# A change to a kernel

A Trainium2 kernel in raw Bass. Each change is traced through the code before it is run; then its result is given, and at the end why.

## The inputs

The reference program's inputs, by name, type and shape:

~~~text
x: float32 [2, 2048, 512]
ctx_1024: float32 [2, 77, 512]
L0_attn_W_in: float32 [1552, 512]
L0_attn_conv_w: float32 [1536, 4]
L0_attn_conv_b: float32 [1536]
L0_attn_A_param: float32 [16]
L0_attn_dt_bias: float32 [16]
L0_attn_W_out: float32 [512, 512]
L0_xattn_q_w: float32 [512, 512]
L0_xattn_q_b: float32 [512]
L0_xattn_k_w: float32 [512, 512]
L0_xattn_k_b: float32 [512]
L0_xattn_v_w: float32 [512, 512]
L0_xattn_v_b: float32 [512]
L0_xattn_o_w: float32 [512, 512]
L0_xattn_o_b: float32 [512]
L0_ffn_slot_query: float32 [1, 16, 512]
L0_ffn_d_Wq: float32 [512, 512]
L0_ffn_d_Wk: float32 [512, 512]
L0_ffn_d_Wv: float32 [512, 512]
L0_ffn_d_Wo: float32 [512, 512]
L0_ffn_d_bq: float32 [512]
L0_ffn_d_bk: float32 [512]
L0_ffn_d_bv: float32 [512]
L0_ffn_d_bo: float32 [512]
L0_ffn_c_Wq: float32 [512, 512]
L0_ffn_c_Wk: float32 [512, 512]
L0_ffn_c_Wv: float32 [512, 512]
L0_ffn_c_Wo: float32 [512, 512]
L0_ffn_c_bq: float32 [512]
L0_ffn_c_bk: float32 [512]
L0_ffn_c_bv: float32 [512]
L0_ffn_c_bo: float32 [512]
L0_ffn_e_ln_g: float32 [16, 512]
L0_ffn_e_ln_b: float32 [16, 512]
L0_ffn_e_W1: float32 [16, 512, 2048]
L0_ffn_e_b1: float32 [16, 2048]
L0_ffn_e_Wg: float32 [16, 512, 2048]
L0_ffn_e_bg: float32 [16, 2048]
L0_ffn_e_W2: float32 [16, 2048, 512]
L0_ffn_e_b2: float32 [16, 512]
~~~

## The kernel

This version passes the check below. Parts that the changes do not touch are left out, as marked.

~~~python
from contextlib import ExitStack
import concourse.bass as bass
import concourse.mybir as mybir
F32 = mybir.dt.float32
ALU = mybir.AluOpType
ACT = mybir.ActivationFunctionType
AX = mybir.AxisListType
P = 128
BATCH, SEQ, D = 2, 2048, 512
TOKENS = BATCH * SEQ
TILES = TOKENS // P
CHUNKS = SEQ // P
KC = D // P
# ... lines 14 to 32 left out
FQ = F // 4
# ... lines 34 to 48 left out
class Stage:
# ... lines 50 to 72 left out
    def sems(self, *names):
        return {n: self.sem(n) for n in names}
# ... lines 75 to 98 left out
MIXER_SEMS = ("zeros", "halo_zeros", "proj_done", "proj_out", "halo_done", "tap_done", "conv_step", "convCB", "prod_done", "convX_step", "convX",
# ... lines 100 to 105 left out
def project_pair(nc, pe, hold, q, bank):
# ... lines 107 to 110 left out
    for i, m in enumerate(PAIRS[q % NP]):
# ... lines 112 to 115 left out
def take_pair(nc, act, hold, q, bank):
# ... lines 117 to 127 left out
    for i in range(2):
        last = nc.scalar.activation(conv[:, m0 + i, :], bank[:, i * BT:(i + 1) * BT], ACT.Identity, bias=convb[:, m0 + i:m0 + i + 1], scale=taps[:, m0 + i, HALO:TAPS])
# ... lines 130 to 144 left out
def add_taps(nc, pool, hold, q):
# ... lines 146 to 148 left out
    pool.wait_ge(s["proj_out"], q + 1)
    pool.wait_ge(s["prod_done"], n)
    for k in range(HALO):
        if k:
            pool.wait_ge(s["convX_step"], 2 * (n - 1) + k)
        last = nc.gpsimd.tensor_tensor(conv, conv, product[:, k, :, :], ALU.add)
        last.then_inc(s["convX_step"] if k < HALO - 1 else s["convX"], 1)
def convolve(nc, dve, hold, q):
    s, b, taps = hold["mix"], q // NP, hold["taps"]
    m0, n = PAIRS[q % NP][0], cb_pairs(q)
    proj, conv = hold["proj"][b % 2], hold["conv"][b % 2]
    dve.wait_ge(s["proj_out"], q + 1)
    dve.wait_ge(s["halo_done"], halo_steps(q))
    if b == 0:
        dve.wait_ge(s["halo_zeros"], 1)
    for k in range(HALO):
        if k:
            dve.wait_ge(s["conv_step"], 2 * (n - 1) + k)
        for i in range(2):
            last = nc.vector.scalar_tensor_tensor(conv[:, m0 + i, :], proj[:, m0 + i, k:k + BT], taps[:, m0 + i, k:k + 1],
                                                  conv[:, m0 + i, :], ALU.mult, ALU.add)
        last.then_inc(s["conv_step"] if k < HALO - 1 else s["convCB"], 1)
def tables_stage(nc, io, hold):
    with Stage(nc, "tab", hold["arena"], PROJ0_AT) as st:
        wdt = st.sb("wdt", [P, KC, HD])
        xblk = [st.sb(f"xblk{i}", [P, SEQ]) for i in range(3)]
        bias = st.sb("bias", [P, 1])
        apar = st.sb("apar", [P, 1])
        zabs = st.sb("zabs", [P, BATCH, 512])
        zrelu = st.sb("zrelu", [P, BATCH, 512])
        zexp = zln = zabs
        arow = zrelu
        atok = st.sb("atok", [P, BATCH, CHUNKS, HEADS])
        carry = st.sb("carry", [P, BATCH, CHUNKS, HEADS])
        carry2 = st.sb("carry2", [P, BATCH, CHUNKS, HEADS])
        cum = st.sb("cum", [P, BATCH, CHUNKS, HEADS])
        neg = st.sb("neg", [P, BATCH, CHUNKS, HEADS])
        pos = st.sb("pos", [P, BATCH, CHUNKS, HEADS])
        cume = st.sb("cume", [P, BATCH, CHUNKS, HEADS])
        norm = st.sb("norm", [P, CHUNKS, HEADS])
        rnorm = st.sb("rnorm", [P, CHUNKS, HEADS])
        tri = st.sb("tri", [P, P])
        ones = st.sb("ones", [P, P])
        wk = shaped(hold["z"][:].rearrange("p b m d -> p (b m d)"), [P, KC, D])
        rate = st.sb("rate", [P, BATCH, CHUNKS, HEADS])
        rateT = st.sb("rateT", [P, 2 * BATCH, P])
        wv = st.sb("wv", [P, KC, D])
        wq, wkT = hold["q_w"], hold["o_w"]
        spare = Place(hold["space"], hold["rows_at"], hold["rows_at"] + 2048)
        ctxT = spare.sb([P, KC, BATCH * CTX])
        kb = st.sb("kb", [P, GROUPS])
        qb = st.sb("qb", [P, GROUPS])
        bk = st.sb("bk", [P, GROUPS])
        vb = st.sb("vb", [CTX, D])
        vtok = hold["v"]
        slotT = st.sb("slotT", [P, KC, SLOTS])
        sqbd = spare.sb([P, GROUPS, HG, SLOTS])
# ... lines 206 to 213 stand in the diff
        win_in = [st.sem(f"win_in{i}") for i in range(3)]
        QB = SEQ // 512
        def small_loads(act):
            act.wait_ge(s["zeros"], 3)
            for q in range(QB):
                act.dma_start(bias[HD * q:HD * q + HEADS, :], io["dt_bias"].rearrange("(h o) -> h o", o=1)).then_inc(s["small"], 16)
                act.dma_start(apar[HD * q:HD * q + HEADS, :], io["A_param"].rearrange("(h o) -> h o", o=1)).then_inc(s["small"], 16)
        SMALL_AP = 2 * QB * 16
        with nc.Block() as block:
            @block.sync
            def _(sp):
                def token_rows(i):
                    b, k = i // KC, i % KC
                    if i >= 3:
                        sp.wait_ge(s["blk_used"], i - 2)
                    sp.dma_start(xblk[i % 3][:], io["xT"][k * P:(k + 1) * P, b * SEQ:(b + 1) * SEQ]).then_inc(blk_in[i % 3], 16)
                def weights_in(dst, src, sem):
                    sp.dma_start(dst[:], src.rearrange("(k p) n -> p k n", p=P)).then_inc(sem, 16)
                def projection_weights(i):
                    n = (2, 0, 1)[i] * D
                    sp.dma_start(hold["win"][:, :, n:n + D], io["WinT"][:, n:n + D].rearrange("(k p) n -> p k n", p=P)).then_inc(win_in[i], 16)
                def mixer_tokens(b):
# ... lines 236 to 242 stand in the diff
                sp.dma_start(wdt[:, :, 0:HEADS], io["WinT"][:, CONV:].rearrange("(k p) n -> p k n", p=P)).then_inc(s["wdt_in"], 16)
                token_rows(0)
                token_rows(1)
                sp.dma_start(hold["taps"][:], io["conv_w"]).then_inc(s["taps_in"], 16)
                sp.dma_start(hold["convb"][:], io["conv_b"]).then_inc(s["taps_in"], 16)
                weights_in(wv, io["v_w"], s["vw_in"])
                token_rows(2)
                sp.dma_start(vb[:], broadcast(io["v_b"].rearrange("(o n) -> o n", o=1), [CTX, D])).then_inc(s["vb_in"], 16)
                for i in range(3, 2 * KC):
                    token_rows(i)
                projection_weights(1)
                projection_weights(2)
                sp.dma_start(slotT[:], io["slotT"].rearrange("(k p) n -> p k n", p=P)).then_inc(s["slot_in"], 16)
                for dst, src in ((qb, io["d_bq"]), (bk, io["d_bk"])):
                    sp.dma_start(dst[:], src).then_inc(s["slot_in"], 16)
                weights_in(wq, io["d_Wq"], s["qw_in"])
                weights_in(wkT, io["d_WkT"], s["kT_in"])
                mixer_tokens(1)
                weights_in(hold["wout"], io["WoutT"], hold["mixer_in"])
                sp.wait_ge(s["rates_out"], 1)
                for b in range(BATCH):
                    for i in range(2):
                        sp.dma_start(io["rates"].rearrange("(i c b g) t -> i b c g t", i=2, b=BATCH, g=GROUPS)[i, b], rateT[:, 2 * b + i, :]).then_inc(s["rates_stored"], 16)
                sp.wait_ge(s["rates_stored"], 16 * 2 * BATCH)
                sp.wait_ge(hold["mixer_in"], 16)
            @block.gpsimd
            def _(pool):
                nc.gpsimd.memset(wdt[:], 0.0).then_inc(s["zeros"], 1)
                nc.gpsimd.memset(bias[:], 0.0).then_inc(s["zeros"], 1)
                nc.gpsimd.memset(apar[:], 0.0).then_inc(s["zeros"], 1)
                nc.gpsimd.memset(hold["ident"][:], 0.0).then_inc(s["zeros"], 1)
                nc.gpsimd.memset(tri[:], 1.0).then_inc(s["zeros"], 1)
                nc.gpsimd.memset(ones[:], 1.0).then_inc(s["zeros"], 1)
                nc.gpsimd.memset(hold["mask"][:], 0.0).then_inc(s["zeros"], 1)
                pool.wait_ge(s["zeros"], 7)
                nc.gpsimd.affine_select(out=hold["ident"][:], in_=hold["ident"][:], compare_op=ALU.not_equal, fill=1.0, base=0,
                                        pattern=[[-1, P]], channel_multiplier=1).then_inc(s["consts"], 1)
                nc.gpsimd.affine_select(out=tri[:], in_=tri[:], compare_op=ALU.is_ge, fill=0.0, base=0,
                                        pattern=[[1, P]], channel_multiplier=-1).then_inc(s["consts"], 1)
                nc.gpsimd.affine_select(out=hold["mask"][:], in_=hold["mask"][:], compare_op=ALU.is_ge, fill=NEG, base=0,
                                        pattern=[[-1, CTX]], channel_multiplier=1).then_inc(s["consts"], 1)
                nc.gpsimd.memset(sqbd[:], 0.0).then_inc(s["zeros"], 1)
                nc.gpsimd.memset(hold["proj"][0][:, :, 0:HALO], 0.0).then_inc(hold["mix"]["halo_zeros"], 1)
                pool.wait_ge(s["consts"], 2)
                nc.gpsimd.tensor_copy(hold["tri"][:], tri[:]).then_inc(s["consts"], 1)
                for q in range(NX):
                    add_taps(nc, pool, hold, q)
            @block.tensor
            def _(pe):
                def step_sizes(i):
                    b, k = i // KC, i % KC
                    pe.wait_ge(blk_in[i % 3], 16 * (i // 3 + 1))
                    for q in range(QB):
# ... lines 296 to 303 stand in the diff
                            last = nc.tensor.matmul(bank[2 + g // 2][:, (g % 2) * 256:(g % 2) * 256 + BATCH * CTX], wk[:, k, g * P:(g + 1) * P],
                                                    ctxT[:, k, :], start=(k == 0), stop=(k == KC - 1))
                    last.then_inc(s["k_ready"], 1)
                def values(b):
                    pe.wait_ge(s["vw_in"], 16)
                    for k in range(KC):
                        last = nc.tensor.matmul(bank[4 + b][0:CTX, :], ctxT[:, k, b * CTX:(b + 1) * CTX], wv[:, k, :],
                                                start=(k == 0), stop=(k == KC - 1))
                    last.then_inc(s["v_ready"], 1)
# ... lines 313 to 325 stand in the diff
                step_sizes(0)
                step_sizes(1)
                values(0)
# ... lines 329 to 340 stand in the diff
                project(3)
                pe.wait_ge(s["exp_ready"], 1)
                pe.wait_ge(s["cum_ready"], 1)
# ... lines 344 to 350 stand in the diff
                    for k in range(KC):
# ... lines 352 to 357 stand in the diff
                    for i in range(2):
                        last = nc.tensor.transpose(RATES[:, (2 * b + i) * P:(2 * b + i + 1) * P], rate[:, b, i * 8:(i + 1) * 8, :], hold["ident"][:])
                last.then_inc(s["rates_turned"], 1)
                pe.wait_ge(s["kT_in"], 16)
                pe.wait_ge(s["sq_ready"], 1)
                pe.wait_ge(s["norm_steps"], 1)
                for k in range(KC):
                    for g in range(GROUPS):
                        last = nc.tensor.matmul(M1[k][:, g * HG * SLOTS:(g + 1) * HG * SLOTS], wkT[:, g, k * P:(k + 1) * P],
                                                sqbd[:, g, :, :], start=True, stop=True)
                    last.then_inc(s["m1_ready"], 1)
                pe.wait_ge(s["rates_out"], 1)
                for g in range(GROUPS):
                    half = (g % 2) * HG * SLOTS
                    last = nc.tensor.matmul(KBIAS[half:half + HG * SLOTS, g // 2:g // 2 + 1], sqbd[:, g, :, :], bk[:, g:g + 1],
                                            start=True, stop=True)
                last.then_inc(s["kbias_ready"], 1)
            @block.scalar
            def _(act):
                small_loads(act)
                act.wait_ge(s["small"], SMALL_AP)
                def take(q):
                    take_pair(nc, act, hold, q, PROJ[q % 2])
                    if q < NX:
                        weigh_taps(nc, act, hold, q)
                act.wait_ge(s["taps_in"], 2 * 16)
                take(0)
# ... lines 385 to 396 stand in the diff
                nc.scalar.activation(pos[:], cum[:], ACT.Exp).then_inc(s["exp_ready"], 1)
                act.wait_ge(s["exp_ready"], 1)
                nc.scalar.activation(hold["decay"][:], neg[:, 0, :, :], ACT.Copy).then_inc(s["tables_ready"], 1)
                for q in range(3, NP):
                    take(q)
                act.wait_ge(s["rates_turned"], 1)
                nc.scalar.activation(rateT[:].rearrange("p i t -> p (i t)"), RATES[:], ACT.Copy).then_inc(s["rates_out"], 1)
                for k in range(KC):
                    act.wait_ge(s["m1_ready"], k + 1)
                    nc.scalar.activation(hold["m1"][:, k, :], M1[k][:, 0:SROWS], ACT.Copy).then_inc(s["m1_done"], 1)
            def running_sums(dve, sums, carry, out, first, before):
                step = first
                for c in range(1, CHUNKS):
                    dve.wait_ge(s["carry_steps"], step)
                    nc.vector.tensor_tensor(carry[:, :, c, :], carry[:, :, c - 1, :],
                                            before.rearrange("p (b c h) -> p b c h", b=BATCH, c=CHUNKS)[:, :, c - 1, :],
                                            ALU.add).then_inc(s["carry_steps"], 1)
                    step += 1
                dve.wait_ge(s["carry_steps"], step)
                return nc.vector.tensor_tensor(out[:], sums.rearrange("p (b c h) -> p b c h", b=BATCH, c=CHUNKS), carry[:], ALU.add)
            @block.vector
            def _(dve):
# ... lines 419 to 424 stand in the diff
                    last = nc.vector.tensor_tensor(hold["k"][:, :, gs, :].rearrange("p b g s -> p g b s"),
                                                   bank[2 + i][:].rearrange("p (g r) -> p g r", g=2)[:, :, 0:BATCH * CTX].rearrange("p g (b s) -> p g b s", b=BATCH),
                                                   broadcast(kb[:, gs].unsqueeze(2).unsqueeze(3), [P, 2, BATCH, CTX]), ALU.add)
                last.then_inc(s["kbd_done"], 1)
                dve.wait_ge(s["vb_in"], 16)
                for b in range(BATCH):
# ... lines 431 to 442 stand in the diff
                running_sums(dve, bank[0][:], carry, cum, 1, bank[1][:]).then_inc(s["cum_ready"], 1)
                convolve(nc, dve, hold, NX)
                dve.wait_ge(s["sums2"], 1)
                running_sums(dve, bank[0][:], carry2, cume, CHUNKS, bank[1][:]).then_inc(s["norm_steps"], 1)
                def by_head(x):
                    return x.rearrange("p c (g h) -> p c g h", g=GROUPS)
                dve.wait_ge(s["exp_ready"], 2)
                dve.wait_ge(s["norm_steps"], 1)
                nc.vector.tensor_tensor(norm[:], pos[:, 1, :, :], cume[:, 1, :, :], ALU.mult).then_inc(s["norm_steps"], 1)
                nc.vector.reciprocal(rate[:, 0, :, :].rearrange("p c (h g) -> p c g h", g=GROUPS), by_head(cume[:, 0, :, :])).then_inc(s["tables_done"], 1)
                dve.wait_ge(s["norm_steps"], 2)
                nc.vector.reciprocal(rnorm[:], norm[:]).then_inc(s["norm_steps"], 1)
                dve.wait_ge(s["norm_steps"], 3)
                nc.vector.tensor_tensor(rate[:, 1, :, :].rearrange("p c (h g) -> p c g h", g=GROUPS), by_head(pos[:, 0, :, :]),
                                        by_head(rnorm[:]), ALU.mult).then_inc(s["tables_done"], 1)
                dve.wait_ge(s["q_ready"], 1)
                for h in range(HG):
                    r = slice(h * HD, (h + 1) * HD)
                    last = nc.vector.tensor_tensor(sqbd[r, :, h, :], bank[2][r, 0:GROUPS * SLOTS].rearrange("p (g q) -> p g q", g=GROUPS),
                                                   broadcast(qb[r, :].unsqueeze(2), [HD, GROUPS, SLOTS]), ALU.add)
                last.then_inc(s["sq_ready"], 1)
                for q in range(NX + 1, NP):
                    convolve(nc, dve, hold, q)
                dve.wait_ge(s["kbias_ready"], 1)
                nc.vector.tensor_scalar(hold["kbias"][:], KBIAS[:, 0:SM], SCALE, None, ALU.mult).then_inc(s["tables_done"], 1)
LN_STEPS = 14
MAGIC = 0x5F3759DF
def norm_factors(nc, dve, sem, first, x, stats):
    n = len(x)
    var, y, t = stats[:, 0:n, 8:9], stats[:, 0:n, 9:10], stats[:, 0:n, 10:11]
    INT = mybir.dt.int32
    for i in range(n):
        last = nc.vector.bn_stats(stats[:, i, 0:6], x[i])
    last.then_inc(sem, 1)
    dve.wait_ge(sem, first + 1)
    nc.vector.memset(var, EPS)
    for i in range(n):
        last = nc.vector.bn_aggr(stats[:, i, 6:8], stats[:, i, 0:6])
    last.then_inc(sem, 1)
    dve.wait_ge(sem, first + 2)
    nc.vector.tensor_tensor(var, var, stats[:, 0:n, 7:8], ALU.add).then_inc(sem, 1)
    dve.wait_ge(sem, first + 3)
    nc.vector.tensor_scalar(y.bitcast(INT), var.bitcast(INT), 1, None, ALU.logical_shift_right).then_inc(sem, 1)
    dve.wait_ge(sem, first + 4)
    nc.vector.tensor_scalar(y.bitcast(INT), y.bitcast(INT), -1.0, float(MAGIC), ALU.mult, ALU.add).then_inc(sem, 1)
    for i in range(3):
        dve.wait_ge(sem, first + 5 + 3 * i)
        nc.vector.tensor_tensor(t, y, y, ALU.mult).then_inc(sem, 1)
        dve.wait_ge(sem, first + 6 + 3 * i)
        nc.vector.scalar_tensor_tensor(t, t, -0.5, var, ALU.mult, ALU.mult).then_inc(sem, 1)
        dve.wait_ge(sem, first + 7 + 3 * i)
        last = nc.vector.scalar_tensor_tensor(y, t, 1.5, y, ALU.add, ALU.mult)
        last.then_inc(sem, 1)
    dve.wait_ge(sem, first + LN_STEPS)
COLUMN_STEPS = 11
def norm_column(nc, dve, sem, first, x, stats):
    var, y, t, half = stats[:, 0, 8:9], stats[:, 0, 9:10], stats[:, 0, 10:11], stats[:, 0, 12:13]
# ... lines 500 to 505 left out
    nc.vector.tensor_scalar(var, var, stats[:, 0, 7:8], None, ALU.add)
    nc.vector.tensor_scalar(half, stats[:, 0, 7:8], EPS, -0.5, ALU.add, ALU.mult).then_inc(sem, 1)
# ... lines 508 to 510 left out
    nc.vector.tensor_scalar(y.bitcast(INT), y.bitcast(INT), -1.0, float(MAGIC), ALU.mult, ALU.add).then_inc(sem, 1)
    for i in range(3):
        dve.wait_ge(sem, first + 5 + 2 * i)
        nc.vector.tensor_scalar(t, y, y, half, ALU.mult, ALU.mult).then_inc(sem, 1)
        dve.wait_ge(sem, first + 6 + 2 * i)
        nc.vector.tensor_scalar(y, t, 1.5, y, ALU.add, ALU.mult).then_inc(sem, 1)
    dve.wait_ge(sem, first + COLUMN_STEPS)
    return nc.vector.tensor_scalar(stats[:, 0, 11:12], stats[:, 0, 6:7], y, -1.0, ALU.mult, ALU.mult)
def layernorm(nc, dve, sem, first, x, stats, out):
    norm_factors(nc, dve, sem, first, x, stats)
    for i in range(len(x)):
        last = nc.vector.tensor_scalar(out[i], x[i], stats[:, i, 6:7], stats[:, i, 9:10], ALU.subtract, ALU.mult)
    return last
def mixer_parts(nc, io, hold, st):
# ... lines 525 to 535 left out
    bank, SC = hold["banks"], hold["score_banks"]
# ... lines 537 to 560 left out
    def project(pe, q):
        if q <= LAST_PAIR:
            project_pair(nc, pe, hold, q, PROJ[q % 2])
    def turn(pe, c):
# ... lines 565 to 568 left out
        if c < LAST:
            for g in range(GROUPS):
                last = nc.tensor.transpose(BTURN[:, g * P:(g + 1) * P], conv[:, 4 + g, at:at + P], hold["ident"][:])
# ... lines 572 to 574 left out
        for g in range(GROUPS):
            last = nc.tensor.transpose(XTURN[:, g * P:(g + 1) * P], conv[:, 8 + g, at:at + P], hold["ident"][:])
# ... lines 577 to 614 left out
    def take(act, q):
        if q <= LAST_PAIR:
            take_pair(nc, act, hold, q, PROJ[q % 2])
            if q % NP < NX:
                weigh_taps(nc, act, hold, q)
    def normalise(act, c):
# ... lines 621 to 623 left out
        for b in range(BATCH):
            last = nc.scalar.activation(x1[u][:, b, :], xr[u][:, b, :], ACT.Identity, bias=stats[u][:, b, 11:12], scale=stats[u][:, b, 9:10])
        last.then_inc(s["x1_done"], 1)
    def weigh_x(dve, c):
        dve.wait_ge(s["x_turned"], c + 1)
        wait_later(dve, s["y_done"], c)
        nc.vector.tensor_tensor(xs[:].rearrange("p (h d) -> p h d", h=HEADS), XTURN[:].rearrange("p (h d) -> p h d", h=HEADS),
                                broadcast(hold["decay"][:, c, :].unsqueeze(2), [P, HEADS, HD]), ALU.mult).then_inc(s["xs_done"], 1)
    def mask_scores(dve, c):
        dve.wait_ge(s["scores_done"], c + 1)
        for h in range(HG):
            nc.vector.tensor_tensor(scores[:, h, :, :], SCORE[h].rearrange("p (g l) -> p g l", g=GROUPS),
                                    broadcast(hold["tri"][:].unsqueeze(1), [P, GROUPS, P]), ALU.mult).then_inc(s["scores_masked"], 1)
    def advance_state(dve, c):
        dve.wait_ge(s["y_done"], c + 1)
        dve.wait_ge(s["state_done"], c + 1)
        for h in range(HG):
            r = slice(h * HD, (h + 1) * HD)
            last = nc.vector.tensor_tensor(state[r, :, r], STATE[r, :].rearrange("p (g q) -> p g q", g=GROUPS)[:, :, r], state[r, :, r], ALU.add)
        last.then_inc(s["state_added"], 1)
    def rate_outputs(dve, c):
# ... lines 645 to 647 left out
        for b in range(BATCH):
            nc.vector.tensor_tensor(yT[:, b, :], Y[:], rateT[c % 2][:, b * GROUPS:(b + 1) * GROUPS, :].rearrange("p g t -> p (g t)"), ALU.mult).then_inc(s["yT_done"], 1)
    def residual(dve, c):
# ... lines 651 to 653 left out
        for b in range(BATCH):
            dve.wait_ge(s["out_done"], 2 * c + b + 1)
            nc.vector.tensor_tensor(xr[u][:, b, :], outputs(c)[b], x_in[u][:, b, :], ALU.add).then_inc(s["res_done"], 1)
    def norm(dve, c):
# ... lines 658 to 661 left out
        nc.vector.scalar_tensor_tensor(stats[u][:, :, 11:12], stats[u][:, :, 6:7], -1.0, stats[u][:, :, 9:10], ALU.mult, ALU.mult).then_inc(s["stats_done"], 1)
    return dict(load_turned=load_turned, load_rates=load_rates, load_residual=load_residual, store=store, project=project, turn=turn, score=score,
                add_to_state=add_to_state, weigh_steps=weigh_steps, project_out=project_out, take_b=take_b, take=take, normalise=normalise,
# ... lines 665 to 689 left out
def cross_rows(nc, io, hold, ring, ring_in, st, first, slots):
# ... lines 691 to 719 left out
    s = st.sems("ob_in", "zeros", "mix_turned", "x1T_done", "q_done", "qT_done", "sc_done", "masked", "top_done", "shifted", "exp_done",
# ... lines 721 to 735 left out
    def turn_x1(pe, t, u, half):
# ... lines 737 to 741 left out
        for k in range(KC):
            last = nc.tensor.transpose(TOK[:, k * P:(k + 1) * P], x1[u][:, k * P:(k + 1) * P], hold["ident"][:])
# ... lines 744 to 763 left out
    def turn_probs(pe, t):
        pe.wait_ge(s["normed"], t + 1)
        for g in range(GROUPS):
            for h in range(HG):
                last = nc.tensor.transpose(SC[0:CTX, g, h * P:(h + 1) * P], pr[:, h * GROUPS + g, :], hold["ident"][:])
# ... lines 769 to 794 left out
    def turn_x2(pe, t, u):
# ... lines 796 to 799 left out
        for k in range(KC):
            last = nc.tensor.transpose(out[:, k * P:(k + 1) * P], x2[u][:, k * P:(k + 1) * P], hold["ident"][:])
# ... lines 802 to 810 left out
    def turn_slots(pe, t):
        pe.wait_ge(s["slot_exp"], t + 1)
        wait_later(pe, s["sp_prT_done"], t)
        for m in range(SM):
            last = nc.tensor.transpose(slot_bank(t)[:, SROWS + m * P:SROWS + (m + 1) * P], sp_pr[:, m, :], hold["ident"][:])
        last.then_inc(s["slot_turned"], 1)
    def weigh_tokens(pe, t, u):
        pe.wait_ge(s["sp_prT_done"], t + 1)
        for m, to in enumerate((TOK, TO)):
# ... lines 820 to 838 left out
    def slot_exponents(act, t):
# ... lines 840 to 845 left out
        for m in range(SM):
            last = nc.scalar.activation(sp_pr[:, m, :], slot_bank(t)[:, m * P:(m + 1) * P], ACT.Exp, bias=shift[:, m:m + 1], scale=SCALE,
# ... lines 848 to 854 left out
    def scale_rows(act, t, u, half):
# ... lines 856 to 858 left out
        nc.scalar.activation(x2[u][:], xr[:], ACT.Identity, bias=stats[:, 0, 11:12], scale=stats[:, 0, 9:10]).then_inc(s["x2_done"], 1)
# ... lines 860 to 867 left out
    def take_scores(dve, t, causal):
# ... lines 869 to 871 left out
        if causal:
            nc.vector.tensor_tensor(probs, src, broadcast(hold["mask"][:].unsqueeze(1).unsqueeze(2), [P, HG, GROUPS, CTX]), ALU.add).then_inc(s["masked"], 1)
# ... lines 874 to 879 left out
    def take_queries(dve, t):
        dve.wait_ge(s["q_done"], t + 1)
        wait_later(dve, s["sc_done"], t)
        nc.vector.tensor_tensor(qT[:], AV[:].rearrange("p (g t) -> p g t", g=GROUPS), broadcast(qbias[:].unsqueeze(2), [P, GROUPS, P]),
                                ALU.add).then_inc(s["qT_done"], 1)
    def slot_maxima(dve, t, b):
# ... lines 886 to 891 left out
        nc.vector.scalar_tensor_tensor(tile_top[:], tile_top[:], SCALE, hold["kbias"][:], ALU.mult, ALU.add).then_inc(s["slot_step"], 1)
# ... lines 893 to 899 left out
    def denominators(dve, t):
        dve.wait_ge(s["exp_done"], t + 1)
        nc.vector.tensor_reduce(den[:], pr[:], AX.X, ALU.add).then_inc(s["den_done"], 1)
# ... lines 903 to 905 left out
    def slot_sums(dve, t, b):
        st_sum = hold["sum"][:, b, :]
        dve.wait_ge(s["slot_exp"], t + 1)
        nc.vector.tensor_tensor(st_sum, st_sum, alpha_of(t)[:], ALU.mult).then_inc(s["slot_sum"], 1)
        dve.wait_ge(s["slot_sum"], 2 * t + 1)
        nc.vector.tensor_tensor(st_sum, st_sum, tile_sum[:], ALU.add).then_inc(s["slot_sum"], 1)
    def add_token(dve, t, b, m):
        z = hold["z"][:, b, m, :]
        dve.wait_ge(s["z_done"], 2 * t + m + 1)
        nc.vector.scalar_tensor_tensor(z, z, alpha_of(t)[:, m:m + 1], (TOK, TO)[m][:], ALU.mult, ALU.add).then_inc(s["z_added"], 1)
    def add_tokens(dve, t, b):
        if isinstance(t, int) and t == 0:
            dve.wait_ge(s["zeros"], 1)
        for m in range(SM):
            add_token(dve, t, b, m)
    def residual(dve, t, u):
# ... lines 922 to 924 left out
        nc.vector.tensor_tensor(xr[:], TO[:], x1b[u][:], ALU.add).then_inc(s["res_done"], 1)
# ... lines 926 to 928 left out
    def add_bias(pool, t, u, half):
        pool.wait_ge(x1_in[u], 16 * (half + 1))
        wait_later(pool, s["res_done"], t - 1)
        nc.gpsimd.tensor_tensor(x1b[u][:], x1[u][:], ob[:], ALU.add).then_inc(s["x1b_done"], 1)
    def normalise(pool, t):
        pool.wait_ge(s["rden_done"], t + 1)
        nc.gpsimd.tensor_tensor(pr[:], pr[:], broadcast(rden[:].unsqueeze(2), [P, HEADS, CTX]), ALU.mult).then_inc(s["normed"], 1)
# ... lines 936 to 954 left out
    with nc.Block() as block:
# ... lines 956 to 1001 left out
        def _(pe):
            pe.wait_ge(mix["zeros"], 1)
            first["project"](pe, NP)
            for c in range(END):
# ... lines 1006 to 1008 left out
                first["project"](pe, q)
                first["add_to_state"](pe, c)
                first["weigh_steps"](pe, c)
                first["project"](pe, q + 1)
                first["project_out"](pe, c)
                first["project"](pe, q + 2)
# ... lines 1015 to 1048 left out
            slots["keep_busy"](pe, 8)
# ... lines 1050 to 1053 left out
            slots["keep_busy"](pe, 6)
            turn_slots(pe, LAST)
            weigh_tokens(pe, LAST, 1)
            slots["keep_busy"](pe, 10)
# ... lines 1058 to 1060 left out
        def _(act):
            first["take"](act, NP)
            for c in range(END):
                q = 3 * c + NP + 1
                first["take_b"](act, c)
                first["take"](act, q)
                if c == END - 2:
                    first["take"](act, q + 1)
                if c:
                    first["normalise"](act, c - 1)
                if c != END - 2:
                    first["take"](act, q + 1)
                first["take"](act, q + 2)
# ... lines 1074 to 1112 left out
        def _(dve):
            nc.vector.memset(hold["top"][:], NEG)
            nc.vector.memset(hold["sum"][:], 0.0)
            dve.wait_ge(mix["zeros"], 1)
# ... lines 1117 to 1183 left out
        def _(pool):
            nc.gpsimd.memset(first["state"][:], 0.0).then_inc(mix["zeros"], 1)
# ... lines 1186 to 1191 left out
            def step(t, u, half, seq):
# ... lines 1193 to 1195 left out
                if isinstance(t, int) and t == 0:
                    pool.wait_ge(mix["res_done"], BATCH * CHUNKS)
                    nc.gpsimd.memset(hold["z"][:], 0.0).then_inc(s["zeros"], 1)
# ... lines 1199 to 1206 left out
def expert_parts(nc, io, hold, ring, ring_in, st):
# ... lines 1208 to 1226 left out
    bias = [d.sb([P, 2, FQ]) for i in range(2)]
# ... lines 1228 to 1242 left out
    y4, k4, v4 = bias[0][:, 0, :], up, gate
# ... lines 1244 to 1247 left out
    bank = [hold["score_banks"][:, i, :] for i in range(4)] + [AV, SLOT, TOK, TO]
    slot_w_in = hold["slot_w_in"]
    s = st.sems("dbv_in", "rows_in", "comb_w_in", "zeros", "consts", "rsum_done", "zn_done", "zn_turned", "znT_done", "ao_done", "aoT_done",
# ... lines 1251 to 1274 left out
    def expert(pe, e, u, half):
        pe.wait_ge(s["hm_done"], e + 1)
        wait_later(pe, s["silu_done"], 2 * e)
        for w in range(2):
# ... lines 1279 to 1289 left out
            for q in range(4):
                last = nc.tensor.matmul(bank[w][q * ROWS:(q + 1) * ROWS, :], pm[u][:, q, :], bias[u][:, w, :], start=False, stop=True)
# ... lines 1292 to 1294 left out
        for i in range(4):
            last = nc.tensor.transpose(bank[2][:, i * P:(i + 1) * P], gu[:].rearrange("r (p i) -> r i p", i=4)[:, i, :], hold["ident"][:])
# ... lines 1297 to 1309 left out
    def masked(dve, e, u):
        wait_later(dve, s["up_done"], 2 * e - 2)
        nc.vector.tensor_tensor(hm[u][:], hT[:], broadcast(pick[:, bass.ds(e, 1), :], [P, KC, ROWS]), ALU.mult)
        nc.vector.tensor_tensor(pm[u][:], quarter[:], broadcast(pick[:, bass.ds(e, 1), :], [P, 4, ROWS]), ALU.mult).then_inc(s["hm_done"], 1)
    def combine_up(dve, e):
        dve.wait_ge(s["silu_done"], 2 * e + 2)
        wait_later(dve, s["gu_turned"], e)
        nc.vector.tensor_tensor(gu[:], up[:], gate[:], ALU.mult).then_inc(s["gu_done"], 1)
# ... lines 1318 to 1367 left out
    def constants(pool):
        nc.gpsimd.memset(pick[:], 0.0).then_inc(s["zeros"], 1)
        nc.gpsimd.memset(fold[:], 0.0).then_inc(s["zeros"], 1)
        nc.gpsimd.memset(even[:], 0.0).then_inc(s["zeros"], 1)
        nc.gpsimd.memset(quarter[:], 0.0).then_inc(s["zeros"], 1)
        pool.wait_ge(s["zeros"], 4)
        nc.gpsimd.affine_select(out=quarter[:], in_=quarter[:], compare_op=ALU.not_equal, fill=1.0, base=0,
                                pattern=[[-1, 4], [0, ROWS]], channel_multiplier=1).then_inc(s["consts"], 1)
        p4 = pick[:].rearrange("p e (b r) -> p e b r", b=BATCH)
        nc.gpsimd.affine_select(out=p4, in_=p4, compare_op=ALU.not_equal, fill=1.0, base=0,
                                pattern=[[1, EXPERTS], [0, BATCH], [-1, SLOTS]], channel_multiplier=0).then_inc(s["consts"], 1)
        for q in range(4):
            if q:
                pool.wait_ge(s["consts"], 2 * q + 2)
            nc.gpsimd.affine_select(out=fold[:], in_=fold[:], compare_op=ALU.not_equal, fill=1.0, base=-q * ROWS,
                                    pattern=[[-1, ROWS]], channel_multiplier=1).then_inc(s["consts"], 1)
            nc.gpsimd.affine_select(out=even[:], in_=even[:], compare_op=ALU.not_equal, fill=0.25, base=-q * ROWS,
                                    pattern=[[0, 4], [-1, ROWS]], channel_multiplier=1).then_inc(s["consts"], 1)
    def biases(pool):
        for i in range(2):
            nc.gpsimd.memset(bias[i][:], 0.0).then_inc(s["zeros"], 1)
        pool.wait_ge(s["zeros"], 6)
        def step(e, u, half):
            wait_later(pool, s["up_done"], 2 * e - 2)
            for w, src in ((0, io["e_b1"]), (1, io["e_bg"])):
                pool.dma_start(bias[u][0:4, w, :], src.rearrange("e (q f) -> e q f", q=4)[bass.ds(e, 1), :, :].rearrange("o q f -> (o q) f")).then_inc(bias_in[u], 16)
# ... lines 1394 to 1397 left out
        nc.gpsimd.memset(kbd[:], 0.0).then_inc(s["zeros"], 1)
        nc.gpsimd.memset(vbd[:], 0.0).then_inc(s["zeros"], 1)
    def keep_busy(pe, n):
        for i in range(n):
            nc.tensor.matmul(bank[2][:, 0:P], hold["ident"][:], hold["ident"][:], start=True, stop=True)
    def turn_tokens(pe, b):
        for m in range(SM):
            i = b * SM + m
            pe.wait_ge(s["zn_done"], i + 1)
            for k in range(KC):
                last = nc.tensor.transpose(bank[i][:, k * P:(k + 1) * P], hold["z"][:, b, m, k * P:(k + 1) * P], hold["ident"][:])
            last.then_inc(s["zn_turned"], 1)
    def multiply(pe):
# ... lines 1411 to 1417 left out
        keep_busy(pe, 6)
# ... lines 1419 to 1424 left out
        for i in range(2):
            keep_busy(pe, 4)
            pe.wait_ge(s["ln_step"], (2, 4)[i])
            if i == 0:
                pe.wait_ge(s["consts"], 10)
            nc.tensor.matmul(bank[7][:, i:i + 1], even[:].rearrange("p q r -> p (q r)"), stats[:, (6, 9)[i]:(7, 10)[i]], start=True, stop=True).then_inc(s["averaged"], 1)
        keep_busy(pe, 12)
        pe.wait_ge(s["h_done"], 1)
        nc.tensor.transpose(bank[6][:, 0:KC * ROWS], h, hold["ident"][:]).then_inc(s["h_turned"], 1)
        experts(pe, lambda e, u, half: expert(pe, e, u, half))
        nc.tensor.matmul(bank[5][:, 0:KC * ROWS], o[:], hold["ident"][:], start=True, stop=False, skip_group_check=True)
# ... lines 1436 to 1491 left out
    def divide_tokens(dve, b, m):
        z = hold["z"][:, b, m, :]
        nc.vector.tensor_scalar(z, z, rsum[:, b, m:m + 1], None, ALU.mult).then_inc(s["zn_done"], 1)
    def normalise(dve):
# ... lines 1496 to 1498 left out
        nc.vector.tensor_tensor(slot, slot, dbo, ALU.add).then_inc(s["o_step"], 1)
        dve.wait_ge(s["dbv_in"], 16)
        dve.wait_ge(s["ao_done"], 1)
        for hh in range(HG):
            r = slice(hh * HD, (hh + 1) * HD)
            src = bank[4][r, :].rearrange("p (gb h q) -> p gb h q", h=HG, q=SLOTS)[:, :, hh, :].rearrange("p (g b) q -> p g b q", g=GROUPS)
            last = nc.vector.tensor_tensor(aoT[r, :, :, :], src,
                                           broadcast(dbv[r, :].unsqueeze(2).unsqueeze(3), [HD, GROUPS, BATCH, SLOTS]), ALU.add)
        last.then_inc(s["aoT_done"], 1)
        dve.wait_ge(s["consts"], 10)
        nc.vector.tensor_tensor(pm[0][:], quarter[:], broadcast(pick[:, 0:1, :], [P, 4, ROWS]), ALU.mult)
        dve.wait_ge(s["o_step"], 1)
        dve.wait_ge(s["wo_done"], 1)
        nc.vector.tensor_tensor(o[:], bank[5][:, 0:P], slot, ALU.add).then_inc(s["ln_step"], 1)
# ... lines 1513 to 1520 left out
        nc.vector.scalar_tensor_tensor(spread, off, off, var, ALU.mult, ALU.add).then_inc(s["ln_step"], 1)
        dve.wait_ge(s["o_step"], 3)
        nc.vector.scalar_tensor_tensor(centred, o[:], middle, ln_g, ALU.subtract, ALU.mult).then_inc(s["o_step"], 1)
        dve.wait_ge(s["averaged"], 2)
        nc.vector.tensor_scalar(half, bank[7][:, 1:2], EPS, -0.5, ALU.add, ALU.mult)
        nc.vector.tensor_scalar(t, bank[7][:, 1:2], EPS, None, ALU.add).then_inc(s["ln_step"], 1)
# ... lines 1527 to 1529 left out
        nc.vector.tensor_scalar(y.bitcast(INT), y.bitcast(INT), -1.0, float(MAGIC), ALU.mult, ALU.add).then_inc(s["ln_step"], 1)
        for i in range(3):
            dve.wait_ge(s["ln_step"], 7 + 2 * i)
            nc.vector.tensor_scalar(t, y, y, half, ALU.mult, ALU.mult).then_inc(s["ln_step"], 1)
            dve.wait_ge(s["ln_step"], 8 + 2 * i)
            nc.vector.tensor_scalar(y, t, 1.5, y, ALU.add, ALU.mult).then_inc(s["ln_step"], 1)
        dve.wait_ge(s["ln_step"], 13)
        dve.wait_ge(s["o_step"], 4)
        nc.vector.scalar_tensor_tensor(h, centred, y, ln_b, ALU.mult, ALU.add).then_inc(s["h_done"], 1)
        nc.vector.tensor_tensor(o[:], o[:], b2, ALU.add)
        dve.wait_ge(s["h_turned"], 1)
        turned = bank[6][:, 0:KC * ROWS]
        nc.vector.tensor_tensor(hm[0][:], turned.rearrange("p (k r) -> p k r", k=KC), broadcast(pick[:, 0:1, :], [P, KC, ROWS]), ALU.mult).then_inc(s["hm_done"], 1)
# ... lines 1543 to 1557 left out
        dve.wait_ge(s["zeros"], 8)
        for src, dst, bias_, ready, done in ((bank[4], kbd, cbk, s["k_done"], s["kbd_done"]), (bank[5], vbd, cbv, s["v_done"], s["vbd_done"])):
            dve.wait_ge(ready, 1)
            for hh in range(HG):
                r = slice(hh * HD, (hh + 1) * HD)
                last = nc.vector.tensor_tensor(dst[r, :, :, hh, :], src[r, 0:GROUPS * ROWS].rearrange("p (g b q) -> p g b q", g=GROUPS, b=BATCH),
                                               broadcast(bias_[r, :].unsqueeze(2).unsqueeze(3), [HD, GROUPS, BATCH, SLOTS]), ALU.add)
            last.then_inc(done, 1)
        for i in range(BATCH * SM):
            dve.wait_ge(s["vo_done"], i + 1)
            nc.vector.scalar_tensor_tensor(hold["vo"][:, i // SM, i % SM, :], cbo[:], 1.0 / HEADS, bank[VO_BANKS[i]][:],
                                           ALU.mult, ALU.add).then_inc(s["vo_out"], 1)
    return dict(fetch_extra=fetch_extra, fetch_rows=fetch_rows, stream=stream, constants=constants, biases=biases, turn_tokens=turn_tokens,
                multiply=multiply, take_tokens=take_tokens, activate=activate_all, invert_sums=invert_sums, divide_tokens=divide_tokens,
                normalise=normalise, keep_busy=keep_busy)
# ... lines 1573 to 1578 left out
def combine_stage(nc, io, hold):
    with Stage(nc, "cmb") as st:
# ... lines 1581 to 1593 left out
        bank = st.banks()
        s = st.sems("sc_done", "sc_out", "top_done", "shifted", "exp_done", "den_done", "rden_done", "normed", "pr_turned", "prT_done",
# ... lines 1596 to 1616 left out
        def turn(pe, i, u):
            pe.wait_ge(s["normed"], i + 1)
            wait_later(pe, s["prT_done"], i - 1)
            for j in range(T2):
                for m in range(SM):
                    at = (j * SM + m) * P
                    last = nc.tensor.transpose(bank[2 + u][:, at:at + P], pr[u][:, j, m * P:(m + 1) * P], hold["ident"][:])
# ... lines 1624 to 1631 left out
        def take_scores(dve, i, u, b):
            dve.wait_ge(s["sc_done"], i + 1)
            wait_later(dve, s["shifted"], i - 1)
            nc.vector.scalar_tensor_tensor(sc[u][:], bank[u][:].rearrange("p (t r) -> p t r", t=T2), SCALE,
                                           broadcast(hold["kb2"][:, b, :, :].rearrange("p g r -> p (g r)").unsqueeze(1), [P, T2, SROWS]),
                                           ALU.mult, ALU.add).then_inc(s["sc_out"], 1)
            dve.wait_ge(s["sc_out"], i + 1)
            nc.vector.tensor_reduce(top[u][:], sc[u][:].rearrange("p t (h q) -> p (t h) q", q=SLOTS), AX.X, ALU.max).then_inc(s["top_done"], 1)
        def denominators(dve, i, u):
            dve.wait_ge(s["exp_done"], i + 1)
            nc.vector.tensor_reduce(den[:], pr[u][:].rearrange("p t (h q) -> p (t h) q", q=SLOTS), AX.X, ALU.add).then_inc(s["den_done"], 1)
# ... lines 1643 to 1645 left out
        def residual(dve, i, u, half):
            dve.wait_ge(x2_in[u], 16 * (half + 1))
            wait_later(dve, s["out_done"], i - 1)
            for j in range(T2):
                dve.wait_ge(s["o_done"], T2 * i + j + 1)
                last = nc.vector.tensor_tensor(xr[u][:, j, :], bank[4 + 2 * u + j][:], x2[u][:, j, :], ALU.add)
# ... lines 1652 to 1654 left out
            nc.vector.scalar_tensor_tensor(stats[u][:, :, 11:12], stats[u][:, :, 6:7], -1.0, stats[u][:, :, 9:10], ALU.mult, ALU.mult).then_inc(s["stats_done"], 1)
# ... lines 1656 to 1662 left out
        def normalise(act, i, u, half):
            act.wait_ge(s["stats_done"], i + 1)
            wait_later(act, stored[u], 16 * half)
            for j in range(T2):
                last = nc.scalar.activation(out[u][:, j, :], xr[u][:, j, :], ACT.Identity, bias=stats[u][:, j, 11:12], scale=stats[u][:, j, 9:10])
# ... lines 1668 to 1673 left out
        def softmax_norm(pool, i, u):
            pool.wait_ge(s["rden_done"], i + 1)
            nc.gpsimd.tensor_tensor(pr[u][:].rearrange("p t (h q) -> p (t h) q", q=SLOTS), pr[u][:].rearrange("p t (h q) -> p (t h) q", q=SLOTS),
                                    broadcast(rden[u][:].unsqueeze(2), [P, T2 * HEADS, SLOTS]), ALU.mult).then_inc(s["normed"], 1)
# ... lines 1678 to 1755 left out
def decoder_layer(nc, io):
    with Stage(nc, "all") as keep:
        ring = keep.sb("ring", [P, UNITS, UNIT])
        ring_in = [nc.alloc_semaphore(f"ring_in{i}") for i in range(UNITS)]
        hold = dict(
            arena=ring[:].rearrange("p u n -> p (u n)"),
            ident=keep.sb("ident", [P, P]),
# ... lines 1763 to 1782 left out
        with Stage(nc, "att") as att:
# ... lines 1784 to 1795 left out
            with Stage(nc, "mxw") as mxw:
# ... lines 1797 to 1809 left out
                hold["mix"] = mxw.sems(*MIXER_SEMS)
# ... lines 1811 to 1813 left out
INPUTS = {"conv_w": "L0_attn_conv_w", "conv_b": "L0_attn_conv_b", "A_param": "L0_attn_A_param", "dt_bias": "L0_attn_dt_bias",
          "q_w": "L0_xattn_q_w", "q_b": "L0_xattn_q_b", "k_w": "L0_xattn_k_w", "k_b": "L0_xattn_k_b", "v_w": "L0_xattn_v_w",
# ... lines 1816 to 1819 left out
def kernel(**inputs):
# ... lines 1821 to 1838 left out
    for name in ("conv_b", "q_b", "k_b", "d_bq", "d_bk", "d_bv", "c_bq", "c_bk", "c_bv"):
        arrays[name] = np.ascontiguousarray(arrays[name].reshape(-1, P).T)
    nc = bacc.Bacc("TRN2", target_bir_lowering=False, num_devices=1)
    io = {name: nc.dram_tensor(f"in_{name}", a.shape, F32, kind="ExternalInput").ap() for name, a in arrays.items()}
# ... lines 1843 to 1850 left out
~~~

## The check

Each version is built for the chip and then run in the instruction-level simulator with its race detector on. The run must end, and the outputs must be finite and agree with the reference within bounds. A version can fail by a data race, a semaphore race, a deadlock, NaN or inf, wrong values, a read of memory that it has not written, or a refusal by the build. The simulator fills memory that was never written with NaN and refuses most reads of bytes that still belong to an earlier tile.

## Change 1, to the kernel above

~~~diff
--- before.py
+++ after.py
@@ -206,8 +206,8 @@
         bank = st.banks()
         PROJ, RATES = bank[6:8], bank[5]
         M1, KBIAS = (bank[0], bank[1], bank[3], bank[4]), bank[5]
-        s = st.sems("consts", "zeros", "small", "wdt_in", "ctx_in", "kw_in", "vw_in", "qw_in", "kT_in", "vb_in", "slot_in", "taps_in", "blk_used",
-                    "dt_ready", "softplus", "dt_steps", "a_ready", "a_turned", "atok_ready", "cum_ready", "exp_ready",
+        s = st.sems("consts", "zeros", "small", "wdt_in", "ctx_in", "kb_in", "kw_in", "vw_in", "qw_in", "kT_in", "vb_in", "slot_in", "taps_in", "blk_used",
+                    "dt_ready", "softplus", "logs", "dt_steps", "a_ready", "a_turned", "atok_ready", "cum_ready", "exp_ready",
                     "sums1", "sums2", "carry_steps", "norm_steps", "tables_ready", "tables_done", "rates_turned", "rates_out", "rates_stored", "k_ready", "v_ready", "vtok_ready",
                     "q_ready", "sq_ready", "m1_ready", "kbias_ready", "kbd_done", "m1_done")
         blk_in = [st.sem(f"blk_in{i}") for i in range(3)]
@@ -236,7 +236,7 @@
                     sp.dma_start(hold["xT"][b][:], io["xT"][:, b * BT:(b + 1) * BT].rearrange("(k p) n -> p k n", p=P)).then_inc(hold["xT_in"][b], 16)
                 weights_in(wk, io["k_w"], s["kw_in"])
                 sp.dma_start(ctxT[:], io["ctxT"].rearrange("(k p) n -> p k n", p=P)).then_inc(s["ctx_in"], 16)
-                sp.dma_start(kb[:], io["k_b"]).then_inc(s["ctx_in"], 16)
+                sp.dma_start(kb[:], io["k_b"]).then_inc(s["kb_in"], 16)
                 projection_weights(0)
                 mixer_tokens(0)
                 sp.wait_ge(s["zeros"], 1)
@@ -296,8 +296,11 @@
                         last = nc.tensor.matmul(bank[b][HD * q:HD * (q + 1), :], wdt[:, k, :], xblk[i % 3][:, q * 512:(q + 1) * 512],
                                                 start=(k == 0), stop=(k == KC - 1))
                     last.then_inc(s["blk_used"], 1)
+                def keep_busy(n):
+                    for i in range(n):
+                        nc.tensor.matmul(bank[6][:, 0:P], hold["ident"][:], hold["ident"][:], start=True, stop=True)
                 def keys():
-                    pe.wait_ge(s["ctx_in"], 2 * 16)
+                    pe.wait_ge(s["ctx_in"], 16)
                     pe.wait_ge(s["kw_in"], 16)
                     for g in range(GROUPS):
                         for k in range(KC):
@@ -313,13 +316,15 @@
                 def turn_steps(b):
                     pe.wait_ge(s["kbd_done"], 1)
                     pe.wait_ge(s["consts"], 2)
-                    pe.wait_ge(s["a_ready"], b + 1)
+                    pe.wait_ge(s["a_ready"], 2 - b)
                     for sub in range(4):
                         last = nc.tensor.transpose(bank[2 + b][:, sub * P:(sub + 1) * P], arow[:, b, sub * P:(sub + 1) * P], hold["ident"][:])
                     last.then_inc(s["a_turned"], 1)
                 def project(q):
                     pe.wait_ge(win_in[q // 2], 16)
                     project_pair(nc, pe, hold, q, PROJ[q % 2])
+                pe.wait_ge(s["consts"], 1)
+                keep_busy(16)
                 keys()
                 project(0)
                 pe.wait_ge(s["wdt_in"], 16)
@@ -329,12 +334,14 @@
                 step_sizes(2)
                 step_sizes(3)
                 values(1)
-                for i in range(KC, 2 * KC):
-                    step_sizes(i)
-                turn_steps(0)
+                step_sizes(4)
                 project(1)
+                step_sizes(5)
+                step_sizes(6)
+                step_sizes(7)
                 project(2)
                 turn_steps(1)
+                turn_steps(0)
                 pe.wait_ge(s["atok_ready"], BATCH)
                 nc.tensor.matmul(bank[0][:], tri[:], atok[:], start=True, stop=True)
                 nc.tensor.matmul(bank[1][:], ones[:], atok[:], start=True, stop=True).then_inc(s["sums1"], 1)
@@ -344,7 +351,6 @@
                 nc.tensor.matmul(bank[0][:], tri[:], neg[:], start=True, stop=True)
                 nc.tensor.matmul(bank[1][:], ones[:], neg[:], start=True, stop=True).then_inc(s["sums2"], 1)
                 project(4)
-                project(5)
                 pe.wait_ge(s["qw_in"], 16)
                 pe.wait_ge(s["slot_in"], 3 * 16)
                 for g in range(GROUPS):
@@ -352,6 +358,7 @@
                         last = nc.tensor.matmul(bank[2][:, g * SLOTS:(g + 1) * SLOTS], wq[:, k, g * P:(g + 1) * P], slotT[:, k, :],
                                                 start=(k == 0), stop=(k == KC - 1))
                 last.then_inc(s["q_ready"], 1)
+                project(5)
                 pe.wait_ge(s["tables_done"], BATCH)
                 pe.wait_ge(s["vtok_ready"], BATCH)
                 for b in range(BATCH):
@@ -385,12 +392,13 @@
                 for b in range(BATCH):
                     act.wait_ge(s["blk_used"], KC * (b + 1))
                     nc.scalar.activation(zabs[:, b, :], bank[b][:], ACT.Abs, bias=bias[:]).then_inc(s["softplus"], 1)
-                    nc.scalar.activation(zrelu[:, b, :], bank[b][:], ACT.Relu, bias=bias[:]).then_inc(s["softplus"], 1)
-                    act.wait_ge(s["softplus"], 4 * b + 2)
+                    act.wait_ge(s["softplus"], 2 * b + 1)
                     nc.scalar.activation(zexp[:, b, :], zabs[:, b, :], ACT.Exp, scale=-1.0).then_inc(s["softplus"], 1)
-                    act.wait_ge(s["softplus"], 4 * b + 3)
-                    nc.scalar.activation(zln[:, b, :], zexp[:, b, :], ACT.Ln, bias=1.0).then_inc(s["softplus"], 1)
-                take(1)
+                    if b == 0:
+                        take(1)
+                for b in (1, 0):
+                    act.wait_ge(s["softplus"], 2 * b + 2)
+                    nc.scalar.activation(zln[:, b, :], zexp[:, b, :], ACT.Ln, bias=1.0).then_inc(s["logs"], 1)
                 take(2)
                 act.wait_ge(s["cum_ready"], 1)
                 nc.scalar.activation(neg[:], cum[:], ACT.Exp, scale=-1.0).then_inc(s["exp_ready"], 1)
@@ -419,6 +427,7 @@
                 nc.vector.memset(carry[:, :, 0, :], 0.0)
                 nc.vector.memset(carry2[:, :, 0, :], 0.0).then_inc(s["carry_steps"], 1)
                 dve.wait_ge(s["small"], SMALL_AP)
+                dve.wait_ge(s["kb_in"], 16)
                 dve.wait_ge(s["k_ready"], 1)
                 for i in range(GROUPS // 2):
                     gs = slice(2 * i, 2 * i + 2)
@@ -431,12 +440,16 @@
                     dve.wait_ge(s["v_ready"], b + 1)
                     nc.vector.tensor_tensor(vtok[:, b, :], bank[4 + b][0:CTX, :], vb[:], ALU.add).then_inc(s["vtok_ready"], 1)
                 for b in range(BATCH):
-                    dve.wait_ge(s["softplus"], 4 * (b + 1))
-                    nc.vector.tensor_tensor(arow[:, b, :], zrelu[:, b, :], zln[:, b, :], ALU.add).then_inc(s["dt_steps"], 1)
-                    dve.wait_ge(s["dt_steps"], b + 1)
-                    nc.vector.tensor_scalar(arow[:, b, :], arow[:, b, :], apar[:], None, ALU.mult).then_inc(s["a_ready"], 1)
-                for b in range(BATCH):
-                    dve.wait_ge(s["a_turned"], b + 1)
+                    dve.wait_ge(s["blk_used"], KC * (b + 1))
+                    nc.vector.tensor_scalar(zrelu[:, b, :], bank[b][:], bias[:], 0.0, ALU.add, ALU.max).then_inc(s["dt_steps"], 1)
+                    dve.wait_ge(s["dt_steps"], 2 * b + 1)
+                    nc.vector.tensor_scalar(zrelu[:, b, :], zrelu[:, b, :], apar[:], None, ALU.mult).then_inc(s["dt_steps"], 1)
+                dve.wait_ge(s["dt_steps"], 2 * BATCH)
+                for i, b in enumerate((1, 0)):
+                    dve.wait_ge(s["logs"], i + 1)
+                    nc.vector.scalar_tensor_tensor(arow[:, b, :], zln[:, b, :], apar[:], zrelu[:, b, :], ALU.mult, ALU.add).then_inc(s["a_ready"], 1)
+                for i, b in enumerate((1, 0)):
+                    dve.wait_ge(s["a_turned"], i + 1)
                     nc.vector.tensor_copy(atok[:, b, :, :].rearrange("p (q i) h -> p i q h", q=QB),
                                           bank[2 + b][:].rearrange("p (i q h) -> p i q h", i=4, q=QB)[:, :, :, 0:HEADS]).then_inc(s["atok_ready"], 1)
                 dve.wait_ge(s["sums1"], 1)
~~~

### Trace

1. The diff, hunk by hunk.
 - Semaphores: adds `kb_in` and `logs`.
 - SP: the `kb` load now increments `kb_in`, not `ctx_in`.
 - PE: `keep_busy(n)` is new and writes `bank[6][:, 0:P]` from `hold["ident"]`. `keys()` now waits `ctx_in` for 16.
 - PE: `turn_steps(b)` waits `a_ready >= 2 - b`. `pe.wait_ge(s["consts"], 1)` and `keep_busy(16)` precede `keys()`.
 - PE order: step 4, `project(1)`, steps 5 to 7, `project(2)`, `turn_steps(1)`, `turn_steps(0)`.
 - PE: `project(5)` moves behind the slot query matmuls in bank 2.
 - ACT: Relu is removed, `softplus` counts 2 per batch, `take(1)` moves between the batches, and Ln runs for b = 1 then 0 on `logs`.
 - DVE: waits `kb_in`.
 - DVE: the Relu becomes a `tensor_scalar` out of `bank[b]`, then a multiply by `apar`, then `scalar_tensor_tensor` into `arow`. The copies to `atok` go b = 1, 0.

2. `ctx_in` and `kb_in`. Does `ctx_in >= 16` cover `ctxT`? Only the `ctxT` load now increments it, so 16 is that DMA's full count. `kb` is read only by the DVE add after `k_ready`, which now follows `dve.wait_ge(s["kb_in"], 16)`. Each DMA has its own semaphore, so neither count can be filled by the other.

3. `keep_busy(16)`. Who writes `ident` first? Pool clears it, waits `zeros >= 7`, then runs the `affine_select` that raises `consts` to 1. It is the first of three selects on one engine, and the later ones write `tri` and `mask`. Could a later select supply that first increment? The Trainium skill, on PSUM, calls the GpSimd queue strict FIFO, though the GPSIMD page warns that cores are not mutually barred. An instruction completes only when all eight cores are done, and each core takes them in order, so the first increment belongs to `ident`.
 The output is bank 6, which is `PROJ[0]`. Its next printed user is `project(0)` on the same PE queue, whose writes land in issue order. No reader exists before it. This access closes.

4. Could the new PE order hang? `token_rows(7)` waits `blk_used >= 5`. Step 4 is the fifth and stands before `project(1)`, whose `win_in[0]` load was issued earlier. `project(2)` needs `win_in[1]`, issued after `token_rows(7)`; that wait is met by step 4. ACT's `take(1)` waits for pair 1, whose matmuls depend on bank 7 and not on steps 5 to 7. The body of `project_pair` is partly left out, but its bank's previous pair for q = 2 is pair 0, taken first. Nothing printed makes a circle here.

5. `project(5)` behind the queries: `qw_in` and `slot_in` are issued by SP after `projection_weights(2)`, with no wait on pair 5. DVE reaches `convolve(5)` only after `q_ready`, which PE now raises sooner. ACT takes 3, 4 and 5 in order. Bank 2 is free because `atok_ready >= 2` was waited on before the sums. No cycle appears.

6. ACT counts. b = 0: Abs makes `softplus` 1, the wait is 1, Exp makes 2. b = 1: Abs makes 3, the wait is 3, Exp makes 4. Ln for b = 1 waits 4 and makes `logs` 1; Ln for b = 0 waits 2 and makes `logs` 2. `zexp = zln = zabs` are in place on one engine, with waits between the dependent operations. These match.

7. DVE counts and values. `dt_steps` goes 1, 2 for b = 0 and 3, 4 for b = 1; the inner waits are 1 and 3, and the last wait is `2 * BATCH` = 4. Then `logs >= 1` serves b = 1 and `logs >= 2` serves b = 0. `arow = zrelu`, so the result is ln·a + relu·a, equal to the former (relu + ln)·a up to rounding. `bias` and `apar` are covered by `small` at `SMALL_AP`. Pointer scalar plus immediate is a legal pair, and only one tensor input comes from PSUM.
 `a_ready` = 1 means b = 1, and `turn_steps(1)` waits 1; `turn_steps(0)` waits 2. `a_turned` 1 releases the copy from bank 3, and 2 the copy from bank 2. The reversal is consistent throughout.

8. The moved read of `bank[b]`. ACT has `act.wait_ge(s["blk_used"], KC * (b + 1))` followed by Abs out of `bank[b][:]`. DVE has the same wait followed by `nc.vector.tensor_scalar(zrelu[:, b, :], bank[b][:], ...)`. Does anything put one after the other?
 For b = 0 both wait 4. DVE passes `v_ready >= 2` first, which PE raises after step 3, but ACT's Abs does not signal DVE before this read. For b = 1 both wait 8. DVE's own predecessors are its b = 0 operations; ACT's are Exp of b = 0 and `take(1)`, which PE can feed before steps 5 to 7. The first value DVE waits on from ACT's softplus chain is `logs`, after the read. DVE's first signal from that chain to ACT is also later. So the two reads are unordered for both batches, and for b = 1 both engines may stand at the same value when step 7 ends.

9. Is a read beside a read harmless there? No byte is altered, so as plain memory traffic it would be. The Trainium skill on PSUM says otherwise of the bank: any two of the three engines on one bank and quadrant at once raise a collision, ScalarE read with VectorE read included, and wrong data can be returned. Both reads span all 128 partitions of a whole bank, so every quadrant is shared. In the passing code, Abs and Relu both ran on ACT, so one queue kept them apart; the move removes that separation.

10. Later writes of banks 0 and 1: the sums start after `atok_ready >= 2`, which follows `a_ready`, hence both DVE reads and, through `logs`, both Abs reads. No write races them.

11. Weighing. Counts, order, initialisation and values close, and no hang appears in the printed lines. The only opening found is the unordered ACT and DVE reads of `bank[0]` and `bank[1]`, possible for b = 0 and likely to overlap for b = 1. Whether the detector counts a read against a read on a bank is not settled by the code. By the bank rule, a PSUM bank conflict is the expected first failure, with a pass the main alternative.

Verdict before the run: it fails with a data race (chance of passing: 48 in 100).

### Result

The version failed with a data race.

~~~text
PsumBankConflict: PSUM bank conflict (core 0): DVE READ(tab_bank0) and the earlier Activation READ(tab_bank0) both use PSUM bank 0, partitions 0-31, and nothing orders them: the earlier instruction is Activation instruction #18 and engine DVE is only synchronized with Activation instructions through #0.
Prior Instruction I-369 : ACT Activation wait:S[tab_blk_used]>=4 out=[dt.float32@all_ring_set+6274:[[24576, 128], [1, 512]]] in=[dt.float32@tab_bank0_set:[[512, 128], [1, 512]], dt.float32@all_ring_set+6272:[[24576, 128], [1, 1]], 1, 0] func=ActivationFunctionType.Abs  update:S[tab_softplus]++1
Current Instruction I-438 : DVE TensorScalarPtr wait:S[tab_blk_used]>=4 out=[dt.float32@all_ring_set+7298:[[24576, 128], [1, 512]]] in=[dt.float32@tab_bank0_set:[[512, 128], [1, 512]], dt.float32@all_ring_set+6272:[[24576, 128], [1, 1]], 0] op0=AluOpType.add reverse0=False op1=AluOpType.max reverse1=False apply_transpose=False is_tensor_scalar_addr=False is_scalar_tensor_tensor=False is_tensor_tensor_scan=False negate_second_output=False  update:S[tab_dt_steps]++1
~~~

## Trying a fix

Step 8 found this fault: the message's Activation I-369 is Abs, and DVE I-438 is the moved `tensor_scalar`; both wait only `tab_blk_used` >= 4 before reading `tab_bank0`. The loop repeats the slip on `bank[1]` at 8, so DVE must follow Abs for each b.

~~~diff
--- before.py
+++ after.py
@@ -441,5 +441,5 @@
                     nc.vector.tensor_tensor(vtok[:, b, :], bank[4 + b][0:CTX, :], vb[:], ALU.add).then_inc(s["vtok_ready"], 1)
                 for b in range(BATCH):
-                    dve.wait_ge(s["blk_used"], KC * (b + 1))
+                    dve.wait_ge(s["softplus"], 2 * b + 1)
                     nc.vector.tensor_scalar(zrelu[:, b, :], bank[b][:], bias[:], 0.0, ALU.add, ALU.max).then_inc(s["dt_steps"], 1)
                     dve.wait_ge(s["dt_steps"], 2 * b + 1)
~~~

Abs raises `softplus` to 1 for b = 0 and 3 for b = 1, so each DVE read follows the ACT read and, through its `blk_used` wait, the matmuls. DVE now also waits behind `take(1)`, but the later `logs` wait already did, and nothing else needs the DVE operations between. The increments share one queue. A second fault hidden by this early stop, perhaps among left-out lines, remains the main risk. Chance of passing: 88 in 100.

The patched version passed the check.

The run confirms that ordering DVE behind Abs clears the message with no second failure; it does not test the b = 1 wait alone, and the patched version was not run on a chip. It cures the fault by fixing one order of the two reads, where the bank rule asks only that they do not overlap. For b = 1 alone, the DVE read now also waits behind `take(1)`, which the bank rule does not ask for. "Wait only" is too narrow: DVE had also passed `v_ready`.

## Why change 1 failed

The deciding rule is from the Trainium skill's PSUM page: two engines must not use one bank and 32-partition quadrant at once, reads against reads included. In the passing kernel Abs and Relu both stood on ACT's FIFO queue, which kept the two reads apart.

A chip would be harmed if the reads overlap: the page measured a collision error and wrong data for ScalarE read with VectorE read.

The trace in hindsight. The forecast was right, by the real cause. Steps 8 and 9 decided it, and both hold. The result settles the doubt in step 11: the detector does count a read against a read on a bank. The named pair is b = 0; the b = 1 pair, which step 11 called likely to overlap, is not shown by a run of its own, though the patched version orders both. Step 4 relied on `project_pair`, partly left out, and step 5 on the left-out value of `NX`; the passing run of the patched version showed no hang. No second fault was named.

To carry over. When an operation on a PSUM bank moves from one engine to another, look for waits that order it with the other engines' remaining accesses, reads included, to that bank in the same 32-partition quadrants; a shared wait on the producer does not order them.
